# A change to a kernel

A Trainium2 kernel in raw Bass. Each change is traced through the code before it is run; then its result is given, and at the end why.

## The inputs

The reference program's inputs, by name, type and shape:

~~~text
L0_attn_x: float32 [8, 256, 128]
L0_attn_wave_w: float32 [16, 128]
L0_attn_wave_b: float32 [16]
L0_attn_kernel_w: float32 [512, 128]
L0_attn_kernel_b: float32 [512]
L0_attn_out_w: float32 [128, 128]
L0_ffn_ln_g: float32 [128]
L0_ffn_ln_b: float32 [128]
L0_ffn_abel_w: float32 [128, 128]
L0_ffn_abel_b: float32 [128]
L0_ffn_gate_w_moe: float32 [128, 8]
L0_ffn_gate_b_moe: float32 [8]
L0_ffn_w1: float32 [8, 128, 512]
L0_ffn_b1: float32 [8, 512]
L0_ffn_w2: float32 [8, 512, 128]
L0_ffn_b2: float32 [8, 128]
L0_ffn_gens: float32 [3, 128, 128]
L0_ffn_mix_w: float32 [256, 1]
L0_ffn_mix_b: float32 [1]
L1_attn_qkv_w: float32 [384, 128]
L1_attn_qkv_b: float32 [384]
L1_attn_proj_w: float32 [128, 128]
L1_attn_proj_b: float32 [128]
L1_ffn_Wg: float32 [128, 8]
L1_ffn_W1: float32 [8, 128, 256]
L1_ffn_W2: float32 [8, 128, 256]
L1_ffn_W3: float32 [8, 256, 128]
~~~

## The kernel

This version passes the check below. Parts that the changes do not touch are left out, as marked.

~~~python
from contextlib import ExitStack
import concourse.bass as bass
from concourse import mybir
F32 = mybir.dt.float32
F32R = mybir.dt.float32r
U32 = mybir.dt.uint32
ALU = mybir.AluOpType
ACT = mybir.ActivationFunctionType
AX = mybir.AxisListType.X
P = 128
B, L, C = 8, 256, 128
TOK = B * L
NT = TOK // P
# ... lines 14 to 16 left out
GB = 4
# ... lines 18 to 20 left out
E = 8
DF = 512
HID = 256
NH, HD = 16, 8
CH = 512
TC = CH // P
# ... lines 27 to 31 left out
def V(nc, own, eng):
    sem, state = own
    def link(ins):
        state[0] += 1
        ins.then_inc(sem, 1)
        eng.wait_ge(sem, state[0])
    return link
def loop_link(sem, eng, it, per):
    state = [0]
    def link(ins):
        state[0] += 1
        ins.then_inc(sem, 1)
        eng.wait_ge(sem, it * per + state[0])
    link.state = state
    return link
# ... lines 47 to 50 left out
def build(nc, x_tok, x_T, x_conv, kw, kbias, outwT, cst, edges, ident_d, ln_gb, abel_w, abel_b, gate_w, gate_b,
          w1, b1, w2, b2, gens, mix_w, mix_b, wqkv, bqkv, wv, bv, proj_w, proj_b, wg, w31, w32, w33, kd, out):
    top = ExitStack()
    def alloc(ctx):
        def sb(name, shape, dt=F32):
            return ctx.enter_context(nc.sbuf_tensor(name, shape, dt))
        def ps(name, shape):
            return ctx.enter_context(nc.psum_tensor(name, shape, F32))
        def sem(name):
            s = ctx.enter_context(nc.semaphore(name))
            if "dve" not in name:
                started.append(s)
            return s
        return sb, ps, sem
# ... lines 65 to 69 left out
    with top:
        sb, _, _ = alloc(top)
        ident = sb("ident", [P, P])
        ones_row = sb("ones_row", [1, P])
        eps_t = sb("eps_t", [P, 1])
        sT = sb("sT", [P, TOK])
        rot = sb("rot", [P, P])
# ... lines 77 to 83 left out
        with ExitStack() as ctx:
            sb, ps, sem = alloc(ctx)
# ... lines 86 to 101 left out
            def _(sp):
                start_at_one(sp)
                for dst, src in ((kw_s, kw), (kb_s, kbias), (ident, ident_d), (cst_s, cst), (edges_s, edges)):
                    sp.dma_start(dst[:], src).then_inc(loaded, 16)
                with sp.Fori(0, NT // 2) as r:
                    for u in range(2):
                        sp.wait_ge(mm[u], 1 + r)
                        sp.dma_start(xs[u][:], x_conv[bass.ds(r * 2 + u, 1), :, :].rearrange("o c p -> (o c) p"))\
                            .then_inc(x_in[u], 16)
                sp.wait_ge(loaded, 1 + 80)
# ... lines 112 to 126 left out
            def _(act):
                with act.Fori(0, NT // 2) as r:
                    for u in range(2):
                        act.wait_ge(mm[u], 1 + r + 1)
                        act.wait_ge(k_dma[u], 1 + r * 16)
                        nc.scalar.copy(kst[u][:], kps[u][:]).then_inc(k_out[u], 1)
# ... lines 133 to 141 left out
            def _(pool):
                nc.gpsimd.memset(eps_t[:], EPS)
                nc.gpsimd.memset(ones_row[:], 1.0).then_inc(ones_set, 1)
            @block.vector
            def _(v):
# ... lines 147 to 151 left out
                for u in range(2):
                    v.wait_ge(w_out[u], 1 + NT // 2)
                nc.vector.memset(sT[:, 0:1], 0.0).then_inc(wave_done, 1)
# ... lines 155 to 167 left out
        with ExitStack() as ctx:
            sb, ps, sem = alloc(ctx)
# ... lines 170 to 181 left out
            def _(sp):
                for m in range(6):
                    sp.dma_start(gs[:, m, :], gens[m]).then_inc(g_in, 16)
                sp.wait_ge(g_in, 96)
# ... lines 186 to 221 left out
            def _(pe):
# ... lines 223 to 249 left out
                nc.tensor.transpose(gp[:, 1, 0:P], r01[:], ident[:]).then_inc(pe_done, 1)
# ... lines 251 to 253 left out
        with ExitStack() as ctx:
            sb, ps, sem = alloc(ctx)
            xn = sb("xn", [P, NT, P])
            XM = sb("XM", [P, NT, H0, P])
            XT = sb("XT", [P, TOK])
# ... lines 259 to 297 left out
            def _(sp):
                start_at_one(sp)
                sp.dma_start(xn[:], x_tok.rearrange("(n p) c -> p n c", p=P)).then_inc(ld, 16)
                sp.dma_start(XT[:], x_T).then_inc(ld, 16)
                sp.dma_start(ow[:], outwT).then_inc(ld, 16)
                sp.wait_ge(ld, 1 + 48)
                def tile(n, r, g, before):
                    if before:
                        sp.wait_ge(A_ready, n)
# ... lines 307 to 314 left out
                    sp.dma_start(Kr[g][:].rearrange("p h k -> p (h k)"),
                                 bass.AP(base.tensor, off, [[row, P], [1, row]])).then_inc(kin[g], 16)
                in_turn(sp, tile)
            @block.gpsimd
            def _(pool):
# ... lines 320 to 329 left out
                for n in range(NT):
                    dst = bass.AP(xm0.tensor, xm0.offset + n * H0 * P,
                                  [list(xm0.ap[0]), [P + D0, H0], [1, D0]])
                    nc.gpsimd.tensor_copy(dst, xn[:, n, :].rearrange("p (h c) -> p h c", h=H0)).then_inc(xm_done, 1)
# ... lines 334 to 348 left out
            def _(act):
# ... lines 350 to 355 left out
                def mixed(n, r, g):
                    act.wait_ge(y_ready, 1 + n + 1)
                    act.wait_ge(o_ready, 1 + n)
                    nc.scalar.copy(yS[:], yps[:, 0:P]).then_inc(ys_ready, 1)
                def tile(n, r, g, before):
# ... lines 361 to 366 left out
                    for h in range(H0):
                        last = nc.scalar.activation(
                            tts[g][:, :, h, :], cls[g][:, :, h, :], ACT.Abs,
                            scale=par[:, F2, bass.ds(n, 1), h:h + 1].rearrange("p a b -> p (a b)"))
# ... lines 371 to 373 left out
                act.wait_ge(xm_done, 1 + NT)
# ... lines 375 to 378 left out
            def _(pe):
                pe.wait_ge(xm_done, 1 + NT)
# ... lines 381 to 406 left out
            def _(v):
                v.wait_ge(const_set, 1 + 1)
                v.wait_ge(ld, 1 + 48)
                PER = 37
                def add_residual(n, r, g):
                    v.wait_ge(o_ready, 1 + n + 1)
                    dst = sT[:, g * GB * L:(g + 1) * GB * L].rearrange("p (b a e) -> p b a e", b=GB, e=R8)
                    src = XT[:, g * GB * L:(g + 1) * GB * L].rearrange("p (b a e) -> p b a e", b=GB, e=R8)
                    nc.vector.tensor_tensor(
                        dst[:, :, :, bass.ds(r, 1)].rearrange("p b a e -> p b (a e)"),
                        src[:, :, :, bass.ds(r, 1)].rearrange("p b a e -> p b (a e)"),
                        ops[:, 0:P].rearrange("p (b a) -> p b a", b=GB), ALU.subtract).then_inc(o_used, 1)
                def tile(n, r, g, before):
# ... lines 420 to 425 left out
                    nc.vector.scalar_tensor_tensor(flat(cl[:]), flat(cl[:]), MAGIC, flat(tt_[:]),
                                                   ALU.subtract, ALU.subtract).then_inc(g_ready, 1)
# ... lines 428 to 446 left out
                    wide = lambda ap: bass.AP(ap.tensor, ap.offset, [list(ap.ap[0]), [0, H0]])
# ... lines 448 to 482 left out
                    link(nc.vector.tensor_tensor(
                        Am[:, :, bass.ds(r, VW)].rearrange("p h (c q) -> p h c q", q=R8),
                        tt_[:, 0].rearrange("p h (c q) -> p h c q", q=R8),
                        bc(Ks[g][:], 3, R8), ALU.mult))
                    a8 = Am[:, :, bass.ds(r + R8, 1)]
                    d3 = [list(x) for x in a8.ap]
                    a8 = bass.AP(a8.tensor, a8.offset, d3[:-1] + [[R8, NBLK - 1]])
                    link(nc.vector.tensor_tensor(a8, a8, q1[:, 1, :, 1:], ALU.add))
                    ab = Am[:, :, R8:R8 + 1]
                    ab = bass.AP(ab.tensor, ab.offset, [list(x) for x in ab.ap][:-1] + [[L - 1, 2]])
                    nc.vector.tensor_tensor(ab, ab, ends[:], ALU.subtract).then_inc(A_ready, 1)
                    if before:
                        add_residual(*before)
                    assert link.state[0] == PER, link.state[0]
                in_turn(v, tile)
                add_residual(NT - 1, R8 - 1, 1)
        par_ctx.close()
        sb, _, _ = alloc(top)
        xs_all = sb("xs_all", [P, NT, P])
        xT_all = sb("xT_all", [P, TOK])
        return finish(nc, alloc, start_at_one, ident, ones_row, eps_t, sT, rot, xs_all, xT_all, ln_gb, abel_w, abel_b, gate_w, gate_b,
# ... lines 504 to 510 stand in the diff
        one = lambda k: stats[:, 0:count, k:k + 1]
        link(nc.vector.tensor_tensor(mv[:, 0:count, 0:1], one(1), one(4), ALU.add))
        link(nc.vector.tensor_tensor(one(0), one(1), one(4), ALU.subtract))
        link(nc.vector.tensor_tensor(one(2), one(2), one(5), ALU.add))
        link(nc.vector.scalar_tensor_tensor(one(0), one(0), C / 4.0, one(0), ALU.mult, ALU.mult))
        link(nc.vector.tensor_scalar(mv[:, 0:count, 0:1], mv[:, 0:count, 0:1], 0.5, None, ALU.mult))
        nc.vector.tensor_tensor(mv[:, 0:count, 1:2], one(2), one(0), ALU.add).then_inc(sqrt_go, 1)
        v.wait_ge(sqrt_done, 1 + n + 1)
        link(nc.vector.reciprocal(std[:, 0:count], std[:, 0:count]))
# ... lines 520 to 547 stand in the diff
        sb, ps, sem = alloc(ctx)
        w1s = sb("w1s", [P, E, DF])
        w2s = sb("w2s", [P, E, 4, C])
        b1s = sb("b1s", [P, E * 4])
        b2s = sb("b2s", [E, C])
        aw = sb("aw", [P, C])
        abr = sb("abr", [1, C])
        gw = sb("gw", [P, E])
        gbr = sb("gbr", [1, E])
        gb = sb("gb", [P, 2])
# ... lines 558 to 598 stand in the diff
        def _(sp):
            start_at_one(sp)
            for dst, src in ((w1s[:], w1.rearrange("e d f -> d e f")),
                             (w2s[:], w2.rearrange("e (k f) d -> f e k d", f=P)),
                             (b1s[:], b1), (b2s[:], b2), (aw[:], abel_w), (abr[:], abel_b), (gw[:], gate_w),
                             (gbr[:], gate_b), (gb[:], ln_gb), (mixs[:].rearrange("p a c -> p (a c)"), mix_w),
                             (mb[:], mix_b)):
                sp.dma_start(dst, src).then_inc(wl, 16)
            sp.wait_ge(wl, 1 + 176)
        @block.gpsimd
# ... lines 609 to 641 stand in the diff
                        if m >= 2:
# ... lines 643 to 650 stand in the diff
                    for t in range(TC):
                        for k in range(4):
                            last = nc.tensor.matmul(eo[e % 2][:, t * C:(t + 1) * C], hT[e % 2][:, k, t * P:(t + 1) * P],
# ... lines 654 to 769 stand in the diff
        bqk = sb("bqk", [P, 2, 4])
        lo_bias = sb("lo_bias", [P, 2, 4])
        lo_row = sb("lo_row", [P, 2])
        wvs = sb("wvs", [P, C])
        bvr = sb("bvr", [1, C])
        pw = sb("pw", [P, C])
        pbr = sb("pbr", [1, C])
        xb = sb("xb", [P, L])
# ... lines 778 to 788 left out
        qk_ps = [ps(f"qk_ps{u}", [P, 512]) for u in range(2)]
        s_ps = [ps(f"s_ps{u}", [P, 512]) for u in range(2)]
        st_ps = [ps(f"st_ps{u}", [P, 512]) for u in range(2)]
        o_ps = [ps(f"o_ps{u}", [P, 512]) for u in range(2)]
        v_ps, tail_ps = s_ps
        weights_in, staged = sem("weights_in"), sem("staged5")
# ... lines 795 to 813 left out
        def _(sp):
            start_at_one(sp)
            for dst, src in ((wqk[:].rearrange("p a b c -> p (a b c)"), wqkv),
# ... lines 817 to 819 left out
                sp.dma_start(dst, src).then_inc(weights_in, 16)
            sp.wait_ge(weights_in, 1 + 128)
        @block.gpsimd
        def _(pool):
# ... lines 824 to 829 left out
            with pool.Fori(0, B) as b:
                pool.wait_ge(proj_ready, 1 + PJ * b)
                nc.gpsimd.tensor_copy(xb[:], xT_all[:, bass.ds(b * L, L)]).then_inc(staged, 1)
        @block.tensor
        def _(pe):
# ... lines 835 to 865 left out
            def batch(b, u, before):
                if b is not None:
                    pe.wait_ge(staged, 1 + b + 1)
# ... lines 869 to 925 left out
        def _(act):
            act.wait_ge(weights_in, 1 + 128)
            def high(b, i, which, pair):
                act.wait_ge(proj_ready, 1 + PJ * b + i + 1)
                for j in range(2):
                    g = 2 * pair + j
                    last = nc.scalar.activation(hi[i % 2][:, j, :], qk_ps[i % 2][:, j * L:(j + 1) * L], ACT.Identity,
                                                bias=lo_bias[:, which, g:g + 1], scale=lo_row[:, which:which + 1])
                last.then_inc(hi_ready, 1)
            def batch(b, u, before):
# ... lines 936 to 938 left out
                if before is not None:
                    for h in range(NH):
# ... lines 941 to 943 left out
                        nc.scalar.activation(pt[h % 4][:].rearrange("p t q -> p (t q)"), st_ps[h % 2][:],
                                             ACT.Exp, scale=SCALE).then_inc(p_ready, 1)
# ... lines 946 to 954 left out
        def _(v):
            v.wait_ge(weights_in, 1 + 128)
            v.wait_ge(pool_set, 1 + 4)
            def split(b, i, u, which, pair):
                v.wait_ge(hi_ready, 1 + PJ * b + i + 1)
                dst = (qf, kf)[which][u]
                for j in range(2):
                    g = 2 * pair + j
                    last = nc.vector.scalar_tensor_tensor(dst[:, g, :], qk_ps[i % 2][:, j * L:(j + 1) * L],
                                                          bqk[:, which, g:g + 1], hi[i % 2][:, j, :].bitcast(F32),
                                                          ALU.add, ALU.subtract)
                last.then_inc(proj_used, 1)
            def batch(b, u, before):
# ... lines 968 to 985 left out
                if b is not None:
                    split(b, 4, u, 0, 0)
                    split(b, 5, u, 0, 1)
                if before is not None:
                    v.wait_ge(ob_ready, 1 + before + 1)
                    link = loop_link(dve, v, before, 1)
                    heads = [qk_ps[t][:].rearrange("p (h d) -> p h d", h=NH) for t in range(2)]
                    for t in range(2):
                        ins = nc.vector.reciprocal(den[:, t, :],
                                                   heads[t][:, :, HD:HD + 1].rearrange("p h d -> p (h d)"))
                    link(ins)
                    for t in range(2):
                        last = nc.vector.tensor_tensor(o[:, t, :].rearrange("p (h d) -> p h d", h=NH),
                                                       heads[t][:, :, 0:HD], bc(den[:, t, :], 2, HD), ALU.mult)
# ... lines 1000 to 1003 left out
                    x2 = xs_all[:, bass.ds(before * 2, 2), :]
                    nc.vector.tensor_tensor(x2, tail_ps[:, L:L + 2 * C].rearrange("p (t c) -> p t c", t=2), x2, ALU.add)\
                        .then_inc(pj_used, 1)
            in_turn(v, batch)
    with ExitStack() as ctx:
        sb, ps, sem = alloc(ctx)
        wgs = sb("wgs", [P, E])
        wa = sb("wa", [P, E, HID])
# ... lines 1012 to 1040 stand in the diff
        def _(sp):
            start_at_one(sp)
            for dst, src in ((wgs[:], wg), (wa[:], w31.rearrange("e d f -> d e f")),
                             (wb[:], w32.rearrange("e d f -> d e f")),
# ... lines 1045 to 1079 stand in the diff
                    pe.wait_ge(S["e_used6"], 1 + q * E + e - 1) if e >= 1 else pe.wait_ge(S["e_used6"], 1 + q * E)
                    for t in range(TC):
                        for k in range(2):
                            last = nc.tensor.matmul(eo[e % 2][:, t * C:(t + 1) * C], hid[e % 2][:, k, t * P:(t + 1) * P],
                                                    wc[:, e, k, :], start=(k == 0), stop=(k == 1))
                    last.then_inc(S["e_ready6"], 1)
                up(0)
                for e in range(1, E):
                    up(e)
                    down(e - 1)
# ... lines 1090 to 1125 stand in the diff
                        v.wait_ge(S["silu_done"], 1 + q * 16 + m + 1)
# ... lines 1127 to 1141 stand in the diff
                gated(0)
                for e in range(1, E):
# ... lines 1144 to 1153 stand in the diff
    from concourse.bass_utils import run_bass_kernel_spmd
    a = {k: np.asarray(v) for k, v in inputs.items()}
    x = a["L0_attn_x"].reshape(TOK, C)
    f32 = np.float32
    ar = {}
    ar["x_tok"] = x
    ar["x_T"] = x.T
    ar["x_conv"] = x.reshape(2, GB, A32, R8, C).transpose(3, 0, 4, 1, 2).reshape(NT, C, P)
# ... lines 1162 to 1213 left out
~~~

## The check

Each version is built for the chip and then run in the instruction-level simulator with its race detector on. The run must end, and the outputs must be finite and agree with the reference within bounds. A version can fail by a data race, a semaphore race, a deadlock, NaN or inf, wrong values, a read of memory that it has not written, or a refusal by the build. The simulator fills memory that was never written with NaN and refuses most reads of bytes that still belong to an earlier tile.

## Change 1, to the kernel above

~~~diff
--- before.py
+++ after.py
@@ -504,7 +504,7 @@
                       w1, b1, w2, b2, mix_w, mix_b, wqkv, bqkv, wv, bv, proj_w, proj_b, wg, w31, w32, w33, out)
 def finish(nc, alloc, start_at_one, ident, ones_row, eps_t, sT, rot, xs_all, xT_all, ln_gb, abel_w, abel_b, gate_w, gate_b,
            w1, b1, w2, b2, mix_w, mix_b, wqkv, bqkv, wv, bv, proj_w, proj_b, wg, w31, w32, w33, out):
-    def norm_link(link, v, src, dst, mv, stats, std, sqrt_go, sqrt_done, n, count, done=None):
+    def norm_link(link, v, src, dst, mv, stats, std, sqrt_go, sqrt_done, n, count, done=None, parts=1):
         for t in range(count):
             ins = nc.vector.bn_stats(stats[:, t, :], src[:, t, :])
         link(ins)
@@ -520,28 +520,29 @@
         for t in range(count):
             ins = nc.vector.tensor_scalar(dst[:, t, :], src[:, t, :], mv[:, t, 0:1], std[:, t:t + 1],
                                           ALU.subtract, ALU.mult)
-        link(ins) if done is None else ins.then_inc(done, 1)
-    def route_link(link, v, lg_ps, lg, m8, i8, i8f, dd, wd, it8, exp_go, exp_done, n):
+            if done is not None and (t + 1) % (count // parts) == 0:
+                ins.then_inc(done, 1)
+        if done is None:
+            link(ins)
+    def route_link(link, v, lg_ps, lg, m8, i8, i8f, dd, wd, it8, exp_go, exp_done):
         link(nc.vector.tensor_copy(lg[:], lg_ps))
-        nc.vector.memset(dd[:, 0, 0:1], 0.0)
-        for t in range(TC):
+        for t in range(NT):
             ins = nc.vector.max(m8[:, t, :], lg[:, t, :])
         link(ins)
-        nc.vector.memset(dd[:, 0, 0:1], 0.0)
-        for t in range(TC):
+        for t in range(NT):
             ins = nc.vector.max_index(i8[:, t, :], m8[:, t, :], lg[:, t, :])
         link(ins)
         link(nc.vector.tensor_copy(i8f[:], i8[:, :, 0:2]))
         nc.vector.tensor_tensor(dd[:, :, 0:1], m8[:, :, 1:2], m8[:, :, 0:1], ALU.subtract).then_inc(exp_go, 1)
-        v.wait_ge(exp_done, 1 + n + 1)
+        v.wait_ge(exp_done, 1 + 1)
         link(nc.vector.tensor_scalar(dd[:, :, 1:2], dd[:, :, 0:1], 1.0, None, ALU.add))
         link(nc.vector.reciprocal(dd[:, :, 1:2], dd[:, :, 1:2]))
         link(nc.vector.tensor_tensor(dd[:, :, 0:1], dd[:, :, 0:1], dd[:, :, 1:2], ALU.mult))
-        for t in range(TC):
-            link(nc.vector.tensor_scalar(wd[:, t, :], it8[:], i8f[:, t, 0:1], dd[:, t, 1:2],
-                                         ALU.is_equal, ALU.mult))
-            link(nc.vector.tensor_scalar(lg[:, t, :], it8[:], i8f[:, t, 1:2], dd[:, t, 0:1],
-                                         ALU.is_equal, ALU.mult))
+        for t in range(NT):
+            nc.vector.tensor_scalar(wd[:, t, :], it8[:], i8f[:, t, 0:1], dd[:, t, 1:2], ALU.is_equal, ALU.mult)
+            last = nc.vector.tensor_scalar(lg[:, t, :], it8[:], i8f[:, t, 1:2], dd[:, t, 0:1],
+                                           ALU.is_equal, ALU.mult)
+        link(last)
         link(nc.vector.tensor_tensor(wd[:], wd[:], lg[:], ALU.add))
     flat2 = lambda ap: ap.rearrange("p a b -> p (a b)")
     with ExitStack() as ctx:
@@ -558,41 +559,37 @@
         mixs = sb("mixs", [P, 2, C])
         mb = sb("mb", [P, 1])
         it8 = sb("it8", [P, E])
-        sS = sb("sS", [P, CH])
-        x1 = sb("x1", [P, TC, C])
-        xh = sb("xh", [P, TC, C])
-        xnT = sb("xnT", [P, CH])
-        stats = sb("stats", [P, TC, 6])
-        mv = sb("mv", [P, TC, 2])
-        std = sb("std", [P, TC])
-        lg = sb("lg", [P, TC, E])
-        m8 = sb("m8", [P, TC, 8])
-        i8 = sb("i8", [P, TC, 8], U32)
-        i8f = sb("i8f", [P, TC, 2])
-        dd = sb("dd", [P, TC, 2])
-        wd = sb("wd", [P, TC, E])
-        wT = sb("wT", [E, CH])
-        abel = sb("abel", [P, TC, C])
+        x1 = sb("x1", [P, NT, C])
+        xh = sb("xh", [P, NT, C])
+        xnT = sb("xnT", [P, TOK])
+        stats = sb("stats", [P, NT, 6])
+        mv = sb("mv", [P, NT, 2])
+        std = sb("std", [P, NT])
+        lg = sb("lg", [P, NT, E])
+        m8 = sb("m8", [P, NT, 8])
+        i8 = sb("i8", [P, NT, 8], U32)
+        i8f = sb("i8f", [P, NT, 2])
+        dd = sb("dd", [P, NT, 2])
+        wd = sb("wd", [P, NT, E])
+        wT = sb("wT", [E, TOK])
+        abel = sb("abel", [P, NT, C])
         hT = [sb(f"hT{u}", [P, 4, CH]) for u in range(2)]
-        moe = sb("moe", [P, TC, C])
-        moeT = sb("moeT", [P, CH])
-        nona = sb("nona", [P, TC, C])
+        moe = sb("moe", [P, NT, C])
+        moeT = sb("moeT", [P, TOK])
+        nona = sb("nona", [P, NT, C])
         junk = sb("junk", [P, C])
-        z = sb("z", [P, TC, 2])
-        y = sb("y", [P, TC, C])
-        tpa, lps, eo = ps("tpa", [P, 512]), ps("lps", [P, 512]), [ps(f"eo{u}", [P, 512]) for u in range(2)]
-        hps = [ps(f"hps{u}", [P, 512]) for u in range(2)]
-        ab_ps = ps("ab_ps", [P, 512])
-        wt_ps = ps("wt_ps", [P, 512])
+        z = sb("z", [P, NT, 2])
+        wide, work = ps("wide", [P, TC, 512]), ps("work", [P, TC, 512])
+        hps = [work[:, u, :] for u in range(2)]
+        eo = [work[:, 2 + u, :] for u in range(2)]
         wl_iota = sem("wl_iota")
-        wl, staged, dve = sem("wl"), sem("staged"), sem("f_dve")
+        wl, dve, dve_loop = sem("wl"), sem("f_dve"), sem("f_dve_loop")
         tp_s, tp_x, tp_w, tp_m, tp_y = (sem(f"tp_{k}") for k in "sxwmy")
         sqrt_go, sqrt_done, exp_go, exp_done = sem("sqrt_go"), sem("sqrt_done"), sem("exp_go"), sem("exp_done")
-        xn_ready, lg_ready, wT_ready, ab_ready, ab_act = (sem(k) for k in ("xn_ready", "lg_ready", "wT_ready",
-                                                                            "ab_ready", "ab_act"))
-        bias_ready, h_ps, h_ready, e_ready, e_used = (sem(k) for k in ("bias_ready", "h_ps", "h_ready", "e_ready", "e_used"))
-        moe_ready, moeT_ready, rot_ready, z_go, z_done = (sem(k) for k in ("moe_ready", "moeT_ready", "rot_ready",
-                                                                           "z_go", "z_done"))
+        xh_ready, xn_ready, lg_ready, wd_ready, wT_ready, ab_ready, ab_act = (
+            sem(k) for k in ("xh_ready", "xn_ready", "lg_ready", "wd_ready", "wT_ready", "ab_ready", "ab_act"))
+        h_ps, h_ready, e_ready, e_used = (sem(k) for k in ("h_ps", "h_ready", "e_ready", "e_used"))
+        moeT_ready, rot_ready, z_go, z_done = (sem(k) for k in ("moeT_ready", "rot_ready", "z_go", "z_done"))
         x2_ready, x2T_done = sem("x2_ready"), sem("x2T_done")
         block = ctx.enter_context(nc.Block())
         @block.sync
@@ -609,33 +606,30 @@
         def _(pool):
             nc.gpsimd.iota(it8[:], pattern=[[1, E]], base=0, channel_multiplier=0,
                            allow_small_or_imprecise_dtypes=True).then_inc(wl_iota, 1)
-            with pool.Fori(0, TOK // CH) as q:
-                pool.wait_ge(tp_s, 1 + q)
-                nc.gpsimd.tensor_copy(sS[:], sT[:, bass.ds(q * CH, CH)]).then_inc(staged, 1)
+        bank = lambda t: wide[:, t // TC, (t % TC) * P:(t % TC + 1) * P]
+        chunks = wide[:].rearrange("p b (t c) -> p (b t) c", t=TC)
         @block.tensor
         def _(pe):
+            for t in range(NT):
+                last = nc.tensor.transpose(bank(t), sT[:, t * P:(t + 1) * P], ident[:])
+            last.then_inc(tp_s, 1)
+            pe.wait_ge(xh_ready, 1 + 1)
+            for t in range(NT):
+                last = nc.tensor.transpose(bank(t), xh[:, t, :], ident[:])
+                if t % TC == TC - 1:
+                    last.then_inc(tp_x, 1)
             pe.wait_ge(wl, 1 + 176)
+            pe.wait_ge(xn_ready, 1 + NT // TC)
+            for t in range(NT):
+                nc.tensor.matmul(eo[1][:, t * E:(t + 1) * E], xnT[:, t * P:(t + 1) * P], gw[:], start=True, stop=False)
+                last = nc.tensor.matmul(eo[1][:, t * E:(t + 1) * E], ones_row[:], gbr[:], start=False, stop=True)
+            last.then_inc(lg_ready, 1)
+            for t in range(NT):
+                nc.tensor.matmul(bank(t), xnT[:, t * P:(t + 1) * P], aw[:], start=True, stop=False)
+                last = nc.tensor.matmul(bank(t), ones_row[:], abr[:], start=False, stop=True)
+                if t % TC == TC - 1:
+                    last.then_inc(ab_ready, 1)
             with pe.Fori(0, TOK // CH) as q:
-                pe.wait_ge(staged, 1 + q + 1)
-                for t in range(TC):
-                    last = nc.tensor.transpose(tpa[:, t * P:(t + 1) * P], sS[:, t * P:(t + 1) * P], ident[:])
-                last.then_inc(tp_s, 1)
-                pe.wait_ge(sqrt_go, 1 + 3 * q + 2)
-                pe.wait_ge(bias_ready, 1 + 2 * q + 1)
-                for t in range(TC):
-                    last = nc.tensor.transpose(tpa[:, t * P:(t + 1) * P], xh[:, t, :], ident[:])
-                last.then_inc(tp_x, 1)
-                pe.wait_ge(xn_ready, 1 + q + 1)
-                for t in range(TC):
-                    tok = xnT[:, t * P:(t + 1) * P]
-                    nc.tensor.matmul(lps[:, t * E:(t + 1) * E], tok, gw[:], start=True, stop=False)
-                    last = nc.tensor.matmul(lps[:, t * E:(t + 1) * E], ones_row[:], gbr[:], start=False, stop=True)
-                last.then_inc(lg_ready, 1)
-                for t in range(TC):
-                    tok = xnT[:, t * P:(t + 1) * P]
-                    nc.tensor.matmul(ab_ps[:, t * C:(t + 1) * C], tok, aw[:], start=True, stop=False)
-                    last = nc.tensor.matmul(ab_ps[:, t * C:(t + 1) * C], ones_row[:], abr[:], start=False, stop=True)
-                last.then_inc(ab_ready, 1)
                 def up(e):
                     for k in range(4):
                         m = e * 4 + k
@@ -643,8 +637,8 @@
                             pe.wait_ge(h_ready, 1 + q * 32 + m - 1)
                         else:
                             pe.wait_ge(h_ready, 1 + q * 32)
-                        nc.tensor.matmul(hps[m % 2][:], w1s[:, e, k * P:(k + 1) * P], xnT[:], start=True, stop=True)\
-                            .then_inc(h_ps, 1)
+                        nc.tensor.matmul(hps[m % 2], w1s[:, e, k * P:(k + 1) * P], xnT[:, bass.ds(q * CH, CH)],
+                                         start=True, stop=True).then_inc(h_ps, 1)
                 def down(e):
                     pe.wait_ge(h_ready, 1 + q * 32 + 4 * e + 4)
                     pe.wait_ge(e_used, 1 + q * E + e - 1) if e >= 1 else pe.wait_ge(e_used, 1 + q * E)
@@ -654,116 +648,124 @@
                                                     w2s[:, e, k, :], start=(k == 0), stop=(k == 3))
                     last.then_inc(e_ready, 1)
                 up(0)
-                pe.wait_ge(bias_ready, 1 + 2 * q + 2)
-                for t in range(TC):
-                    last = nc.tensor.matmul(wt_ps[0:E, t * P:(t + 1) * P], wd[:, t, :], ident[:], start=True, stop=True)
-                last.then_inc(tp_w, 1)
-                pe.wait_ge(wT_ready, 1 + q + 1)
-                for t in range(TC):
-                    last = nc.tensor.matmul(tpa[:, t * C:(t + 1) * C], wT[:, t * P:(t + 1) * P], b2s[:],
-                                            start=True, stop=True)
-                last.then_inc(tp_w, 1)
                 for e in range(1, E):
                     up(e)
                     down(e - 1)
                 down(E - 1)
-                pe.wait_ge(moe_ready, 1 + q + 1)
-                for t in range(TC):
-                    last = nc.tensor.transpose(tpa[:, t * P:(t + 1) * P], moe[:, t, :], ident[:])
+            pe.wait_ge(ab_act, 1 + NT // TC)
+            pe.wait_ge(wd_ready, 1 + 1)
+            for t in range(NT):
+                last = nc.tensor.matmul(bank(t)[0:E, :], wd[:, t, :], ident[:], start=True, stop=True)
+            last.then_inc(tp_w, 1)
+            pe.wait_ge(wT_ready, 1 + NT // TC)
+            pe.wait_ge(e_used, 1 + E * (NT // TC))
+            for b in range(NT // TC):
+                nc.tensor.matmul(wide[:, b, :], b2s[:], wT[:, b * CH:(b + 1) * CH], start=True, stop=False)
+                for t in range(b * TC, b * TC + TC):
+                    last = nc.tensor.matmul(bank(t), moe[:, t, :], ident[:], start=False, stop=(t % TC == TC - 1))
                 last.then_inc(tp_m, 1)
-                pe.wait_ge(moeT_ready, 1 + q + 1)
-                for t in range(TC):
-                    last = nc.tensor.matmul(ab_ps[:, t * C:(t + 1) * C], moeT[:, t * P:(t + 1) * P], rot[:],
-                                            start=True, stop=True)
+            for b in range(NT // TC):
+                pe.wait_ge(moeT_ready, 1 + b + 1)
+                for t in range(b * TC, b * TC + TC):
+                    last = nc.tensor.matmul(work[:, b, (t % TC) * C:(t % TC + 1) * C], moeT[:, t * P:(t + 1) * P],
+                                            rot[:], start=True, stop=True)
                 last.then_inc(rot_ready, 1)
-                pe.wait_ge(x2_ready, 1 + q + 1)
-                for t in range(TC):
-                    last = nc.tensor.transpose(tpa[:, t * P:(t + 1) * P], y[:, t, :], ident[:])
-                last.then_inc(tp_y, 1)
-                pe.wait_ge(x2T_done, 1 + 2 * q + 2)
+            pe.wait_ge(x2_ready, 1 + 1)
+            for t in range(NT):
+                last = nc.tensor.transpose(bank(t), xs_all[:, t, :], ident[:])
+                if t % TC == TC - 1:
+                    last.then_inc(tp_y, 1)
         @block.scalar
         def _(act):
+            def root(n):
+                act.wait_ge(sqrt_go, 1 + n + 1)
+                nc.scalar.activation(std[:], mv[:, :, 1], ACT.Sqrt, bias=eps_t[:], scale=1.0 / C).then_inc(sqrt_done, 1)
+            root(0)
+            root(1)
+            act.wait_ge(exp_go, 1 + 1)
+            nc.scalar.activation(dd[:, :, 0:1], dd[:, :, 0:1], ACT.Exp).then_inc(exp_done, 1)
+            for b in range(NT // TC):
+                act.wait_ge(ab_ready, 1 + b + 1)
+                nc.scalar.activation(flat2(abel[:, b * TC:(b + 1) * TC, :]), wide[:, b, :], ACT.Gelu).then_inc(ab_act, 1)
             act.wait_ge(wl, 1 + 176)
             with act.Fori(0, TOK // CH) as q:
-                def root(n):
-                    act.wait_ge(sqrt_go, 1 + 3 * q + n + 1)
-                    nc.scalar.activation(std[:], mv[:, :, 1], ACT.Sqrt, bias=eps_t[:], scale=1.0 / C).then_inc(sqrt_done, 1)
-                root(0)
-                root(1)
-                act.wait_ge(exp_go, 1 + q + 1)
-                nc.scalar.activation(dd[:, :, 0:1], dd[:, :, 0:1], ACT.Exp).then_inc(exp_done, 1)
-                act.wait_ge(ab_ready, 1 + q + 1)
-                nc.scalar.activation(flat2(abel[:]), ab_ps[:], ACT.Gelu).then_inc(ab_act, 1)
                 for m in range(32):
                     e, k = m // 4, m % 4
                     act.wait_ge(h_ps, 1 + q * 32 + m + 1)
                     if k == 0:
                         act.wait_ge(e_ready, 1 + q * E + e - 1) if e >= 1 else act.wait_ge(e_ready, 1 + q * E)
-                    nc.scalar.activation(hT[e % 2][:, k, :], hps[m % 2][:], ACT.Gelu, bias=b1s[:, m:m + 1])\
+                    nc.scalar.activation(hT[e % 2][:, k, :], hps[m % 2], ACT.Gelu, bias=b1s[:, m:m + 1])\
                         .then_inc(h_ready, 1)
-                act.wait_ge(z_go, 1 + q + 1)
-                nc.scalar.activation(z[:, :, 0:1], z[:, :, 0:1], ACT.Exp, scale=-1.0).then_inc(z_done, 1)
-                root(2)
-                act.wait_ge(tp_y, 1 + q + 1)
-                nc.scalar.copy(xT_all[:, bass.ds(q * CH, CH)], tpa[:]).then_inc(x2T_done, 1)
+            act.wait_ge(tp_w, 1 + 1)
+            for b in range(NT // TC):
+                nc.scalar.copy(wT[:, b * CH:(b + 1) * CH], wide[0:E, b, :]).then_inc(wT_ready, 1)
+            for b in range(NT // TC):
+                act.wait_ge(tp_m, 1 + b + 1)
+                nc.scalar.copy(moeT[:, b * CH:(b + 1) * CH], wide[:, b, :]).then_inc(moeT_ready, 1)
+            act.wait_ge(z_go, 1 + 1)
+            nc.scalar.activation(z[:, :, 0:1], z[:, :, 0:1], ACT.Exp, scale=-1.0).then_inc(z_done, 1)
+            root(2)
+            for b in range(NT // TC):
+                act.wait_ge(tp_y, 1 + b + 1)
+                nc.scalar.copy(xT_all[:, b * CH:(b + 1) * CH], wide[:, b, :]).then_inc(x2T_done, 1)
+            act.wait_ge(x2T_done, 1 + NT // TC)
         @block.vector
         def _(v):
-            PER = 0
             v.wait_ge(wl_iota, 1 + 1)
+            link = V(nc, (dve, [0]), v)
+            v.wait_ge(tp_s, 1 + 1)
+            norm_link(link, v, chunks, x1, mv, stats, std, sqrt_go, sqrt_done, 0, NT)
+            norm_link(link, v, x1, xh, mv, stats, std, sqrt_go, sqrt_done, 1, NT, xh_ready)
             v.wait_ge(wl, 1 + 176)
+            for b in range(NT // TC):
+                v.wait_ge(tp_x, 1 + b + 1)
+                nc.vector.tensor_scalar(xnT[:, b * CH:(b + 1) * CH], wide[:, b, :], gb[:, 0:1], gb[:, 1:2],
+                                        ALU.mult, ALU.add).then_inc(xn_ready, 1)
+            v.wait_ge(lg_ready, 1 + 1)
+            route_link(link, v, eo[1][:, 0:NT * E].rearrange("p (t e) -> p t e", t=NT), lg, m8, i8, i8f, dd, wd,
+                       it8, exp_go, exp_done)
+            nc.vector.memset(junk[:, 0:1], 0.0).then_inc(wd_ready, 1)
+            v.wait_ge(wd_ready, 1 + 1)
             with v.Fori(0, TOK // CH) as q:
-                link = loop_link(dve, v, q, FFN0_LINKS)
-                v.wait_ge(tp_s, 1 + q + 1)
-                s3 = tpa[:].rearrange("p (t c) -> p t c", t=TC)
-                norm_link(link, v, s3, x1, mv, stats, std, sqrt_go, sqrt_done, 3 * q, TC)
-                norm_link(link, v, x1, xh, mv, stats, std, sqrt_go, sqrt_done, 3 * q + 1, TC, bias_ready)
-                v.wait_ge(tp_x, 1 + q + 1)
-                nc.vector.tensor_scalar(xnT[:], tpa[:], gb[:, 0:1], gb[:, 1:2], ALU.mult, ALU.add)\
-                    .then_inc(xn_ready, 1)
-                v.wait_ge(lg_ready, 1 + q + 1)
-                route_link(link, v, lps[:, 0:TC * E].rearrange("p (t e) -> p t e", t=TC), lg, m8, i8, i8f, dd, wd,
-                           it8, exp_go, exp_done, q)
-                nc.vector.memset(junk[:, 0:1], 0.0).then_inc(bias_ready, 1)
-                v.wait_ge(tp_w, 1 + 2 * q + 1)
-                nc.vector.tensor_copy(wT[:], wt_ps[0:E, :]).then_inc(wT_ready, 1)
-                v.wait_ge(tp_w, 1 + 2 * q + 2)
-                link(nc.vector.tensor_copy(flat2(moe[:]), tpa[:]))
+                linked = loop_link(dve_loop, v, q, E * (TC - 1))
                 for e in range(E):
                     v.wait_ge(e_ready, 1 + q * E + e + 1)
                     for t in range(TC):
-                        ins = nc.vector.scalar_tensor_tensor(moe[:, t, :], eo[e % 2][:, t * C:(t + 1) * C],
-                                                             wd[:, t, e:e + 1], moe[:, t, :], ALU.mult, ALU.add)
+                        tile = bass.ds(q * TC + t, 1)
+                        acc = moe[:, tile, :].rearrange("p a c -> p (a c)")
+                        part = eo[e % 2][:, t * C:(t + 1) * C]
+                        weight = wd[:, tile, e:e + 1].rearrange("p a c -> p (a c)")
+                        if e == 0:
+                            ins = nc.vector.tensor_scalar(acc, part, weight, None, ALU.mult)
+                        else:
+                            ins = nc.vector.scalar_tensor_tensor(acc, part, weight, acc, ALU.mult, ALU.add)
                         if t < TC - 1:
-                            link(ins)
+                            linked(ins)
                         else:
                             ins.then_inc(e_used, 1)
                             v.wait_ge(e_used, 1 + q * E + e + 1)
-                nc.vector.memset(junk[:, 0:1], 0.0).then_inc(moe_ready, 1)
-                v.wait_ge(tp_m, 1 + q + 1)
-                nc.vector.tensor_copy(moeT[:], tpa[:]).then_inc(moeT_ready, 1)
-                v.wait_ge(rot_ready, 1 + q + 1)
-                link(nc.vector.tensor_copy(flat2(nona[:]), ab_ps[:]))
-                v.wait_ge(ab_act, 1 + q + 1)
-                for t in range(TC):
-                    for a, src in ((0, abel), (1, nona)):
-                        link(nc.vector.scalar_tensor_tensor(junk[:], src[:, t, :], 1.0, mixs[:, a, :], ALU.mult,
-                                                            ALU.mult, accum_out=z[:, t, a:a + 1]))
-                link(nc.vector.tensor_tensor(z[:, :, 0:1], z[:, :, 0:1], z[:, :, 1:2], ALU.add))
-                nc.vector.tensor_scalar(z[:, :, 0:1], z[:, :, 0:1], mb[:], None, ALU.add).then_inc(z_go, 1)
-                v.wait_ge(z_done, 1 + q + 1)
-                link(nc.vector.tensor_scalar(z[:, :, 1:2], z[:, :, 0:1], 1.0, None, ALU.add))
-                link(nc.vector.reciprocal(z[:, :, 1:2], z[:, :, 1:2]))
-                link(nc.vector.tensor_tensor(flat2(nona[:]), flat2(nona[:]), flat2(abel[:]), ALU.subtract))
-                for t in range(TC):
-                    link(nc.vector.scalar_tensor_tensor(nona[:, t, :], nona[:, t, :], z[:, t, 1:2], abel[:, t, :],
-                                                        ALU.mult, ALU.add))
-                link(nc.vector.scalar_tensor_tensor(flat2(xh[:]), flat2(x1[:]), 2.0, flat2(nona[:]),
-                                                    ALU.mult, ALU.add))
-                norm_link(link, v, xh, y, mv, stats, std, sqrt_go, sqrt_done, 3 * q + 2, TC, x2_ready)
-                v.wait_ge(x2_ready, 1 + q + 1)
-                nc.vector.memset(junk[:, 0:1], 0.0)
-                nc.vector.tensor_copy(xs_all[:, bass.ds(q * TC, TC), :], y[:]).then_inc(x2T_done, 1)
-                assert link.state[0] == FFN0_LINKS, link.state[0]
+            v.wait_ge(ab_act, 1 + NT // TC)
+            for t in range(NT):
+                link(nc.vector.scalar_tensor_tensor(junk[:], abel[:, t, :], 1.0, mixs[:, 0, :], ALU.mult,
+                                                    ALU.mult, accum_out=z[:, t, 0:1]))
+            for b in range(NT // TC):
+                v.wait_ge(rot_ready, 1 + b + 1)
+                link(nc.vector.tensor_copy(flat2(nona[:, b * TC:(b + 1) * TC, :]), work[:, b, :]))
+                for t in range(b * TC, b * TC + TC):
+                    link(nc.vector.scalar_tensor_tensor(junk[:], nona[:, t, :], 1.0, mixs[:, 1, :], ALU.mult,
+                                                        ALU.mult, accum_out=z[:, t, 1:2]))
+            link(nc.vector.tensor_tensor(z[:, :, 0:1], z[:, :, 0:1], z[:, :, 1:2], ALU.add))
+            nc.vector.tensor_scalar(z[:, :, 0:1], z[:, :, 0:1], mb[:], None, ALU.add).then_inc(z_go, 1)
+            link(nc.vector.tensor_tensor(flat2(nona[:]), flat2(nona[:]), flat2(abel[:]), ALU.subtract))
+            link(nc.vector.scalar_tensor_tensor(flat2(x1[:]), flat2(x1[:]), 2.0, flat2(abel[:]), ALU.mult, ALU.add))
+            v.wait_ge(z_done, 1 + 1)
+            link(nc.vector.tensor_scalar(z[:, :, 1:2], z[:, :, 0:1], 1.0, None, ALU.add))
+            link(nc.vector.reciprocal(z[:, :, 1:2], z[:, :, 1:2]))
+            for t in range(NT):
+                ins = nc.vector.scalar_tensor_tensor(xh[:, t, :], nona[:, t, :], z[:, t, 1:2], x1[:, t, :],
+                                                     ALU.mult, ALU.add)
+            link(ins)
+            norm_link(link, v, xh, xs_all, mv, stats, std, sqrt_go, sqrt_done, 2, NT, x2_ready)
     with ExitStack() as ctx:
         sb, ps, sem = alloc(ctx)
         wqk = sb("wqk", [P, 2, 4, P])
@@ -1012,29 +1014,26 @@
         wb = sb("wb", [P, E, HID])
         wc = sb("wc", [P, E, 2, C])
         it8 = sb("it86", [P, E])
-        xc = sb("xc", [P, CH])
-        lg = sb("lg6", [P, TC, E])
-        m8 = sb("m86", [P, TC, 8])
-        i8 = sb("i86", [P, TC, 8], U32)
-        i8f = sb("i8f6", [P, TC, 2])
-        dd = sb("dd6", [P, TC, 2])
-        wd = sb("wd6", [P, TC, E])
+        xc = sb("xc", [P, TOK])
+        lg = sb("lg6", [P, NT, E])
+        m8 = sb("m86", [P, NT, 8])
+        i8 = sb("i86", [P, NT, 8], U32)
+        i8f = sb("i8f6", [P, NT, 2])
+        dd = sb("dd6", [P, NT, 2])
+        wd = sb("wd6", [P, NT, E])
         act_h = [sb(f"act_h{u}", [P, 2, CH]) for u in range(2)]
         hid = [sb(f"hid{u}", [P, 2, CH]) for u in range(2)]
-        moe = sb("moe6", [P, TC, C])
-        y = sb("y6", [P, TC, C])
-        stats = sb("stats6", [P, TC, 6])
-        mv = sb("mv6", [P, TC, 2])
-        std = sb("std6", [P, TC])
-        lps = ps("lps6", [P, 512])
-        tps = ps("tps6", [P, 512])
-        xin = sb("xin6", [P, TC, C])
-        x3 = sb("x36", [P, TC, C])
-        h_ps = [ps(f"h_ps{u}", [P, 512]) for u in range(2)]
-        g_ps = [ps(f"g_ps{u}", [P, 512]) for u in range(2)]
+        y = sb("y6", [P, NT, C])
+        stats = sb("stats6", [P, NT, 6])
+        mv = sb("mv6", [P, NT, 2])
+        std = sb("std6", [P, NT])
+        moe = sb("moe6", [P, NT, C])
+        work = ps("work6", [P, TC, 512])
+        h_ps = [work[:, u, :] for u in range(2)]
+        g_ps = [work[:, 2 + u, :] for u in range(2)]
         eo = [ps(f"eo6{u}", [P, 512]) for u in range(2)]
         names = ("wl6 it8_set staged6 lg_ready6 exp_go6 exp_done6 h_ready6 g_ready6 silu_done hid_done e_ready6 e_used6 "
-                 "sq_go6 sq_done6 y_ready6 stored dve6 x3_ready t_ready6").split()
+                 "sq_go6 sq_done6 y_ready6 stored dve6 dve_loop6 x3_ready t_ready6").split()
         S = {k: sem(k) for k in names}
         block = ctx.enter_context(nc.Block())
         @block.sync
@@ -1045,35 +1044,38 @@
                              (wc[:], w33.rearrange("e (k f) d -> f e k d", f=P))):
                 sp.dma_start(dst, src).then_inc(S["wl6"], 16)
             sp.wait_ge(S["wl6"], 1 + 64)
-            with sp.Fori(0, TOK // CH) as q:
-                sp.wait_ge(S["y_ready6"], 1 + q + 1)
-                sp.dma_start(out[bass.ds(q * CH, CH), :].rearrange("(t p) c -> p t c", p=P), y[:])\
-                    .then_inc(S["stored"], 16)
-            sp.wait_ge(S["stored"], 1 + 16 * (TOK // CH))
+            for b in range(NT // TC):
+                sp.wait_ge(S["y_ready6"], 1 + b + 1)
+                sp.dma_start(out[b * CH:(b + 1) * CH, :].rearrange("(t p) c -> p t c", p=P),
+                             y[:, b * TC:(b + 1) * TC, :]).then_inc(S["stored"], 16)
+            sp.wait_ge(S["stored"], 1 + 16 * (NT // TC))
         @block.gpsimd
         def _(pool):
             nc.gpsimd.iota(it8[:], pattern=[[1, E]], base=0, channel_multiplier=0,
                            allow_small_or_imprecise_dtypes=True).then_inc(S["it8_set"], 1)
         @block.tensor
         def _(pe):
+            pe.wait_ge(S["x3_ready"], 1 + 1)
+            for t in range(NT):
+                last = nc.tensor.transpose(work[:, t // TC, (t % TC) * P:(t % TC + 1) * P], moe[:, t, :], ident[:])
+                if t % TC == TC - 1:
+                    last.then_inc(S["t_ready6"], 1)
             pe.wait_ge(S["wl6"], 1 + 64)
+            pe.wait_ge(S["staged6"], 1 + NT // TC)
+            for t in range(NT):
+                last = nc.tensor.matmul(eo[1][:, t * E:(t + 1) * E], xc[:, t * P:(t + 1) * P], wgs[:],
+                                        start=True, stop=True)
+            last.then_inc(S["lg_ready6"], 1)
             with pe.Fori(0, TOK // CH) as q:
-                pe.wait_ge(S["x3_ready"], 1 + q + 1)
-                for t in range(TC):
-                    last = nc.tensor.transpose(tps[:, t * P:(t + 1) * P], x3[:, t, :], ident[:])
-                last.then_inc(S["t_ready6"], 1)
-                pe.wait_ge(S["staged6"], 1 + q + 1)
-                for t in range(TC):
-                    last = nc.tensor.matmul(lps[:, t * E:(t + 1) * E], xc[:, t * P:(t + 1) * P], wgs[:],
-                                            start=True, stop=True)
-                last.then_inc(S["lg_ready6"], 1)
                 def up(e):
                     for k in range(2):
                         pe.wait_ge(S["hid_done"], 1 + q * 16 + 2 * e + k - 1) if e + k >= 1 else \
                             pe.wait_ge(S["hid_done"], 1 + q * 16)
-                        nc.tensor.matmul(h_ps[k][:], wa[:, e, k * P:(k + 1) * P], xc[:], start=True, stop=True)\
+                        nc.tensor.matmul(h_ps[k], wa[:, e, k * P:(k + 1) * P], xc[:, bass.ds(q * CH, CH)],
+                                         start=True, stop=True)\
                             .then_inc(S["h_ready6"], 1)
-                        nc.tensor.matmul(g_ps[k][:], wb[:, e, k * P:(k + 1) * P], xc[:], start=True, stop=True)\
+                        nc.tensor.matmul(g_ps[k], wb[:, e, k * P:(k + 1) * P], xc[:, bass.ds(q * CH, CH)],
+                                         start=True, stop=True)\
                             .then_inc(S["g_ready6"], 1)
                 def down(e):
                     pe.wait_ge(S["hid_done"], 1 + q * 16 + 2 * e + 2)
@@ -1090,36 +1092,34 @@
                 down(E - 1)
         @block.scalar
         def _(act):
+            def root(n):
+                act.wait_ge(S["sq_go6"], 1 + n + 1)
+                nc.scalar.activation(std[:], mv[:, :, 1], ACT.Sqrt, bias=eps_t[:], scale=1.0 / C)\
+                    .then_inc(S["sq_done6"], 1)
+            root(0)
+            act.wait_ge(S["exp_go6"], 1 + 1)
+            nc.scalar.activation(dd[:, :, 0:1], dd[:, :, 0:1], ACT.Exp).then_inc(S["exp_done6"], 1)
             with act.Fori(0, TOK // CH) as q:
-                def root(n):
-                    act.wait_ge(S["sq_go6"], 1 + 2 * q + n + 1)
-                    nc.scalar.activation(std[:], mv[:, :, 1], ACT.Sqrt, bias=eps_t[:], scale=1.0 / C)\
-                        .then_inc(S["sq_done6"], 1)
-                root(0)
-                act.wait_ge(S["exp_go6"], 1 + q + 1)
-                nc.scalar.activation(dd[:, :, 0:1], dd[:, :, 0:1], ACT.Exp).then_inc(S["exp_done6"], 1)
                 for m in range(16):
                     e, k = m // 2, m % 2
                     act.wait_ge(S["h_ready6"], 1 + q * 16 + m + 1)
                     if m >= 4:
                         act.wait_ge(S["hid_done"], 1 + q * 16 + m - 3)
-                    nc.scalar.activation(act_h[e % 2][:, k, :], h_ps[k][:], ACT.Silu).then_inc(S["silu_done"], 1)
-                root(1)
+                    nc.scalar.activation(act_h[e % 2][:, k, :], h_ps[k], ACT.Silu).then_inc(S["silu_done"], 1)
+            root(1)
         @block.vector
         def _(v):
             v.wait_ge(S["it8_set"], 1 + 1)
+            link = V(nc, (S["dve6"], [0]), v)
+            norm_link(link, v, xs_all, moe, mv, stats, std, S["sq_go6"], S["sq_done6"], 0, NT, S["x3_ready"])
+            for b in range(NT // TC):
+                v.wait_ge(S["t_ready6"], 1 + b + 1)
+                nc.vector.tensor_copy(xc[:, b * CH:(b + 1) * CH], work[:, b, :]).then_inc(S["staged6"], 1)
+            v.wait_ge(S["lg_ready6"], 1 + 1)
+            route_link(link, v, eo[1][:, 0:NT * E].rearrange("p (t e) -> p t e", t=NT), lg, m8, i8, i8f, dd, wd,
+                       it8, S["exp_go6"], S["exp_done6"])
             with v.Fori(0, TOK // CH) as q:
-                link = loop_link(S["dve6"], v, q, FFN1_LINKS)
-                nc.vector.memset(dd[:, 0, 0:1], 0.0)
-                link(nc.vector.tensor_copy(xin[:], xs_all[:, bass.ds(q * TC, TC), :]))
-                norm_link(link, v, xin, x3, mv, stats, std, S["sq_go6"], S["sq_done6"], 2 * q, TC, S["x3_ready"])
-                v.wait_ge(S["t_ready6"], 1 + q + 1)
-                v.wait_ge(S["e_ready6"], 1 + q * E)
-                nc.vector.tensor_copy(xc[:], tps[:]).then_inc(S["staged6"], 1)
-                v.wait_ge(S["lg_ready6"], 1 + q + 1)
-                route_link(link, v, lps[:, 0:TC * E].rearrange("p (t e) -> p t e", t=TC), lg, m8, i8, i8f, dd, wd,
-                           it8, S["exp_go6"], S["exp_done6"], q)
-                link(nc.vector.tensor_copy(moe[:], x3[:]))
+                linked = loop_link(S["dve_loop6"], v, q, E * (TC - 1))
                 def gated(e):
                     for k in range(2):
                         m = 2 * e + k
@@ -1127,15 +1127,18 @@
                         v.wait_ge(S["g_ready6"], 1 + q * 16 + m + 1)
                         if e >= 1:
                             v.wait_ge(S["e_ready6"], 1 + q * E + e - 1)
-                        nc.vector.tensor_tensor(hid[e % 2][:, k, :], act_h[e % 2][:, k, :], g_ps[k][:], ALU.mult)\
+                        nc.vector.tensor_tensor(hid[e % 2][:, k, :], act_h[e % 2][:, k, :], g_ps[k], ALU.mult)\
                             .then_inc(S["hid_done"], 1)
                 def combine(e):
                     v.wait_ge(S["e_ready6"], 1 + q * E + e + 1)
                     for t in range(TC):
-                        ins = nc.vector.scalar_tensor_tensor(moe[:, t, :], eo[e % 2][:, t * C:(t + 1) * C],
-                                                             wd[:, t, e:e + 1], moe[:, t, :], ALU.mult, ALU.add)
+                        tile = bass.ds(q * TC + t, 1)
+                        acc = moe[:, tile, :].rearrange("p a c -> p (a c)")
+                        ins = nc.vector.scalar_tensor_tensor(acc, eo[e % 2][:, t * C:(t + 1) * C],
+                                                             wd[:, tile, e:e + 1].rearrange("p a c -> p (a c)"), acc,
+                                                             ALU.mult, ALU.add)
                         if t < TC - 1:
-                            link(ins)
+                            linked(ins)
                         else:
                             ins.then_inc(S["e_used6"], 1)
                             v.wait_ge(S["e_used6"], 1 + q * E + e + 1)
@@ -1144,10 +1147,7 @@
                     gated(e)
                     combine(e - 1)
                 combine(E - 1)
-                v.wait_ge(S["stored"], 1 + 16 * q)
-                norm_link(link, v, moe, y, mv, stats, std, S["sq_go6"], S["sq_done6"], 2 * q + 1, TC, S["y_ready6"])
-                assert link.state[0] == FFN1_LINKS, link.state[0]
-FFN0_LINKS, FFN1_LINKS = 81, 56
+            norm_link(link, v, moe, y, mv, stats, std, S["sq_go6"], S["sq_done6"], 1, NT, S["y_ready6"], NT // TC)
 def kernel(**inputs):
     import numpy as np
     import concourse.bacc as bacc
~~~

### Trace

1. The diff, hunk by hunk.
- `norm_link`: gains `parts`, so `done` increments every `count // parts` tiles.
- `route_link`: runs over NT=16, drops two memsets of `dd` and `n`, and links once after the 16 `wd`/`lg` pairs.
- FFN0 buffers: grow from TC to NT. PSUM becomes `wide` and `work`, with `hps` and `eo` as views of `work`. Semaphores `xh_ready`, `wd_ready` and `dve_loop` are new; `staged`, `bias_ready` and `moe_ready` go.
- FFN0 engines: norms, gating, rotation and mixing leave the loop; the experts stay in `Fori`.
- FFN1 buffers and engines: the same move, with `moe` doubling as `x3`, `work6` of 4 banks, `eo6` of 2, and `dve_loop6`.
- The `FFN*_LINKS` constants and their asserts go.

2. Space. `wide` and `work` are [128, 4, 512] fp32, 8 KiB per partition each, so 16 KiB: exactly 8 banks. FFN1 uses 4+2. In SBUF, eight FFN0 buffers of 8 KiB make 64, `hT` 16, the expert weights 32, and `sT`/`xs_all`/`xT_all` 24; with the small ones this is near 140 KiB, well below about 208.

3. Link counts. `V` starts at 0 and "f_dve" and "dve6" contain "dve", so they are not started at one. The looped links number 3 per expert, 8 experts: 24 = `E * (TC - 1)`. At q=0 the waits are 1..24, at q=3 73..96. "f_dve_loop" and "dve_loop6" also contain "dve". The counts agree.

4. First use of `wide`. PE writes 16 transposes of `sT` and gives tp_s=2. DVE reads `chunks`, where b steps 512 and t steps 128 with count 4, so (b t) merges to step 128 count 16. `norm_link` 0 ends with `link(ins)`. Norm 1 writes `xh` and increments `xh_ready` only at t=15. PE waits for 2 before overwriting `wide`, after DVE's last read of it.

5. `tp_x` rises at t=3,7,11,15. DVE waits 2,3,4,5 and reads bank b while PE may write b+1, a different bank. PE waits `xn_ready` 5 before the `aw` matmuls overwrite `wide`. ACT's Gelu reads bank b after `ab_ready` 2+b. The next writer waits `ab_act` 5.

6. Logits sit in `eo[1]`, work bank 3, columns 0..127. Can `down(1)` at q=0 overwrite them unread? Its own wait is e_used >= 1, already true at the start. It also waits `h_ready` >= 9. ACT produces those only after `act.wait_ge(exp_go, 1 + 1)`, and DVE issues that subtraction after the linked copy of the logits. The order holds through ACT.

7. `route_link`. The max loop is closed by a link on its last instruction, as are the `max_index` loop and the new pair loop; `lg` is rewritten only after `max_index` finished. The Trainium skill says a same-engine read after write needs a semaphore, and each dependent read follows one. The dropped memsets wrote only `dd[:, 0, 0:1]`, which the subtraction writes before any read. Why they stood there the printed lines do not say; no data rests on them.

8. Expert loop. `up` waits h_ready q*32+m-1, which frees `hps[m%2]`. `down(e)` waits e-1 combines. At e=0 `tensor_scalar` writes `moe` without reading it, so no unwritten bytes are read; later experts follow `e_used`. At q=3, tiles 12..15 are named, inside NT. The moving operand `xnT[:, bass.ds(q * CH, CH)]` is 512 columns, legal in width. The register offset is the one new operand form on PE in the printed lines; nothing shown forbids it.

9. After the loop. `wd[:, t, :]` times `ident` gives [8, 128] in `bank(t)[0:E, :]`; ACT copies four banks to `wT`, and PE waits wT_ready 5 and e_used 33. Then the bias matmul has lhsT [8,128] and rhs [8,512], giving [C, tokens], start=True over the whole bank. The four `moe` matmuls with start=False add onto set bits, each giving moe[t].T. As the PSUM page has it, accumulation happens where the bit is set, so the sum is the old `moeT`. No start=True falls inside the group.

10. Rotation writes work banks 0..3. The last ACT read of `hps` is covered by the h_ready 32 wait in `down(7)`, and the `eo` reads by e_used 33. DVE reads bank b after rot_ready 2+b.

11. Mixing. Old: 2*x1 + abel + z*(nona-abel). New: x1 becomes 2*x1+abel, then nona*z + x1. Equal. ACT's Exp on `z` overlaps only the `nona` and `x1` updates; `z` is next touched after z_done. The third norm uses sqrt_go 4 and `root(2)`. `x2_ready` then frees the transposes of `xs_all`, while `wide` was freed by moeT_ready 5.

12. Waits removed with blocks: `bias_ready`, `moe_ready` and `staged` have no remaining waiter. ACT's order root, root, exp, Gelu, loop, wT, moeT, z, root, xT matches what PE and DVE supply; no cycle appears.

13. FFN1. `moe` gets the norm and x3_ready=2. PE transposes it into `work`, DVE copies to `xc`, and PE waits staged6=5 before `h_ps` overwrites `work`. `combine` starts from `moe`, the same value the old copy gave, after t_ready6=5 shows PE's reads ended. `down(1)` writes `eo[1]` after hid_done, which DVE issues after `route_link`. `root(1)` waits sq_go6=3 after the loop.

14. Starting increments. `start_at_one` stands in omitted lines. If SP adds one to each semaphore in turn, can a wait be met without it? In FFN0 DVE waits `wl` 177 before tp_x, which closes it there. In FFN1 PE now increments `t_ready6` four times before waiting `wl6`, and DVE waits for 2 with no `wl6` wait; two PE increments could replace SP's and one of PE's. x3_ready precedes `t_ready6` in `names`. The first bank would still be finished then, so the data is safe at b=0. At b=1, 3 without SP's increment means three banks done, also safe. In time SP's few increments come long before sixteen norm tiles and a table load. Whether the detector objects depends on the unseen helper; this stays open as a possible semaphore race.

15. Output. parts=4 gives `y_ready6` at t=3,7,11,15; SP waits 2..5, reads four tiles each and waits stored 65. `y` is written once, so the removed `stored` wait protects nothing.

16. Weighing. No certain fault was found. The riskiest new access is the logits in `eo[1]` shared with the expert output, closed by `act.wait_ge(exp_go, 1 + 1)` ahead of `h_ready`. What remains is the unordered start of `t_ready6` and the register offset on PE. The forecast is a pass.

Verdict before the run: it passes the check (chance of passing: 72 in 100).

### Result

The version failed with a semaphore race.

~~~text
SemaphoreRace: DVE (I-5406) waits for semaphore $208 t_ready6 >= 2, which can be met by SP (I-5016) (incremented it to 1), PE (I-5040) (incremented it to 2) and also by PE (I-5040) (incremented it to 2), PE (I-5044) (incremented it to 3), PE (I-5048) (incremented it to 4), PE (I-5052) (incremented it to 5): on hardware the wait may pass after either.
~~~

## Trying a fix

Step 14 names it: SP (I-5016) and PE (I-5040) should make `t_ready6` 2, but PE (I-5044) to PE (I-5052) are ordered neither after DVE (I-5406) nor after SP's increment. PE's `wl6` wait must precede its first `t_ready6` increment.

~~~diff
--- before.py
+++ after.py
@@ -1056,4 +1056,5 @@
         @block.tensor
         def _(pe):
+            pe.wait_ge(S["wl6"], 1 + 64)
             pe.wait_ge(S["x3_ready"], 1 + 1)
             for t in range(NT):
@@ -1061,5 +1062,4 @@
                 if t % TC == TC - 1:
                     last.then_inc(S["t_ready6"], 1)
-            pe.wait_ge(S["wl6"], 1 + 64)
             pe.wait_ge(S["staged6"], 1 + NT // TC)
             for t in range(NT):
~~~

SP issues the `wl6` loads after its starting increments, so every PE increment of `t_ready6` now follows SP's. No count changes, and the loads wait on no engine, so no deadlock arises. In FFN0 `tp_x` is likely covered already: `xh_ready` is created after it, and PE waits for 2 there. A later hidden fault in FFN1 or the output remains the main risk. Chance of passing: 86 in 100.

The patched version passed the check.

The run confirms that heading the PE block with the `wl6` wait ends the race; it was not run on a chip. The patch adds more order than needed: the sixteen transposes now wait for all four weight loads, so that overlap is given up. Placing `t_ready6` before `x3_ready` in `names` would likely do. That, like the forecast's view of `tp_x`, guesses at the left-out `start_at_one`.

## Why change 1 failed

The rule comes from the message: a wait is refused when different sets of increments can meet it. Where every increment adds 1, as here, and the waiting engine is not itself already ordered after any of the counted ones, one that the wait did not count is safe only when ordered after the wait or after the counted ones. Before the change the weight wait headed the PE block, and SP issues those loads after `start_at_one(sp)`, which put each later PE increment behind SP's.

By the code's arithmetic a chip is likely unharmed: SP adds at most 1, so `1 + b + 1` always implies at least b + 1 PE increments, and banks finish in order. Not run on a chip.

The trace in hindsight. Step 14 reached the exact place: "two PE increments could replace SP's and one of PE's". It then asked whether the data is safe, a different question from whether different increments can meet the wait. It also leaned on time: "SP's few increments come long before sixteen norm tiles". Duration orders nothing. Step 16 ranked this behind a pass.

Step 12 listed waits whose semaphores vanished, not the wait that moved below the four increments. Step 14 noted the move and step 16 called the start of `t_ready6` unordered, but neither took the lost order as enough for a refusal.

Its contrast with FFN0 looked at the waiting engine: "DVE waits `wl` 177 before tp_x, which closes it there". That wait puts DVE's wait for `tp_x` behind SP's increment, which does close it; it does not put PE's later increments behind SP's. What does is likely PE's wait on `xh_ready`, created after `tp_x`; in FFN1 `x3_ready` stands before `t_ready6`. The patched version ordered PE and left DVE as it was, and passed. The data argument of step 14 itself holds for all four banks, and the SBUF, PSUM and link counts recount correctly.

To carry over. When work moves above a wait that also orders another engine's starting increments, check each semaphore incremented more than once there: if those increments alone can reach the waited value, the waiting engine is not itself ordered after the starting increment, and the later ones are ordered neither after the wait nor after the starting increment, expect a semaphore race even where the data is safe.
